# A change to a kernel

A Trainium2 kernel in raw Bass. Each change is traced through the code before it is run; then its result is given, and at the end why.

## The inputs

From the reference program:

~~~python
kernel_name = 'mk_gnn_resnorm_d2_gnn_r8_8c7efd'
~~~

The reference program's inputs, by name, type and shape:

~~~text
x: float32 [6250, 160]
src: int32 [200000]
dst: int32 [200000]
edge_attr_4: float32 [200000, 4]
edge_attr_8: float32 [200000, 8]
node_vec1: float32 [6250, 1]
L0_gnn_W_sc_s: float32 [64, 64]
L0_gnn_W_sc_v: float32 [32, 32]
L0_gnn_W1_s: float32 [64, 64]
L0_gnn_W1_v: float32 [32, 32]
L0_gnn_W2_s: float32 [96, 64]
L0_gnn_W2_v: float32 [96, 32]
L0_gnn_W3: float32 [96, 1]
L0_gnn_fcW1: float32 [8, 64]
L0_gnn_fcW2: float32 [64, 192]
L1_gnn_W1: float32 [64, 64]
L1_gnn_W2: float32 [32, 64]
L1_gnn_W3: float32 [64, 32]
L1_gnn_W4: float32 [32, 32]
L1_gnn_W5: float32 [32, 32]
L1_gnn_Ws: float32 [64, 64]
L1_gnn_Wv: float32 [32, 32]
~~~

## The kernel

This version passes the check below. Parts that the changes do not touch are left out, as marked.

~~~python
from contextlib import ExitStack
import numpy as np
import concourse.bass as bass
from concourse import mybir
ALU = mybir.AluOpType
ACT = mybir.ActivationFunctionType
F32 = mybir.dt.float32
I32 = mybir.dt.int32
BF16 = mybir.dt.bfloat16
AX = mybir.AxisListType
P = 128
NODES, EDGES = 6250, 200000
MUL0, MUL1 = 64, 32
D = MUL0 + 3 * MUL1
NY = 4
RAD, HID = 8, 64
WNUM = 2 * MUL0 + 2 * MUL1
CH = 7
CHUNK = CH * P
NCH = -(-EDGES // CHUNK)
RING = 4
assert NCH % RING == 0
TILES = NCH * CH
EPAD = TILES * P
WIN = P // NY
FRONT = (CH + 1) // 2
SPAN = FRONT * P
G = 7
NT = -(-NODES // P)
NG = NT // G
PAIRS = [(a, b) for b in range(3) for a in range(3)]
TERMS = len(PAIRS) - 1
K_HALF = TERMS * RAD
assert 2 * K_HALF <= P
STEP_EDGES = RING * CHUNK
SUB = RAD * STEP_EDGES // P
XT_RING = 3
assert NG * G == NT and NG % XT_RING == 1
LOOPS = NCH // RING
ROW = NY * D
BLOCKS = ROW // P
PIECE = 512
TOTAL_ROWS = (LOOPS - 1) * PIECE
BATCH = 5
EARLY, LATE = 2, (LOOPS - 1) // BATCH - 2
EARLY_NODES = EARLY * BATCH * PIECE // NY
assert TOTAL_ROWS >= (NODES + WIN) * NY
PROD = 2 * D
OUTS = (1 + D, D)
INV3, INV6 = 1 / np.sqrt(3.0), 1 / np.sqrt(6.0)
MIX = 1 / np.sqrt(MUL0 + MUL1)
C1 = np.sqrt(3.0 / (MUL0 + 2 * MUL1))
LIN_S, LIN_V = 1 / np.sqrt(MUL0), 1 / np.sqrt(MUL1)
NEIGHBORS = 10.0
EPS = 1e-5
TURN = 2 * np.pi
TURN_HI = 6.28125
TURN_MID = float(np.float32(TURN - TURN_HI))
TURN_LO = float(TURN - TURN_HI - TURN_MID)
ROUND = 1.5 * 2.0**23
PI_IN = 3.1415925
def split_in_three(nc, dve, value, rest, parts):
    nc.vector.tensor_copy(parts[:, 0, :], value)
    dve.drain()
    nc.vector.tensor_tensor(rest, value, parts[:, 0, :], ALU.subtract)
    dve.drain()
    nc.vector.tensor_copy(parts[:, 1, :], rest)
    dve.drain()
    nc.vector.tensor_tensor(rest, rest, parts[:, 1, :], ALU.subtract)
    dve.drain()
    return nc.vector.tensor_copy(parts[:, 2, :], rest)
def store_parts(eng, keep, i, b, parts, stored):
    eng.dma_start(keep["radial_parts"].rearrange("(l a p j) -> l p a j", a=3, p=P, j=SUB)[
        bass.ds(i * 3 + b, 1)].rearrange("l p a j -> (l p) a j"), parts).then_inc(stored, 16)
def load_and_embed(nc, io, keep):
    with ExitStack() as ctx:
        def sb(name, shape, dt=F32):
            return ctx.enter_context(nc.sbuf_tensor(name, shape, dt))
        def sem(name):
            return ctx.enter_context(nc.semaphore(name))
# ... lines 81 to 84 left out
        map0_scale = sb("map0_scale", [P, BLOCKS, 1])
        dst_int = sb("dst_int", [P, TILES], I32)
        dst_chunks = sb("dst_chunks", [NCH // 2, 2, CHUNK], I32)
        warm = sb("warm", [P, 1])
        raw = sb("first_raw", [P, 2 * SUB])
        rest = sb("first_rest", [P, 2 * SUB])
        parts = sb("first_parts", [P, 3, 2 * SUB], BF16)
        fc1_rows = sb("fc1_rows", [P, 2 * HID])
        fc1_masks = sb("fc1_masks", [P, 3])
        fc1_rest = sb("fc1_rest", [P, 2 * HID])
        fc1_parts = sb("fc1_parts", [P, 3, 2 * HID], BF16)
        range_rows = sb("range_rows", [NCH // 2, 2, 2], I32)
        least = sb("least", [P, 2, 2 * LOOPS])
        banks = ctx.enter_context(nc.psum_tensor("embed_banks", [P, G, 512], F32))
        embed_in = sem("embed_in")
        embed_scaled = sem("embed_scaled")
        weights_in = sem("weights_in")
        attr_in = sem("attr_in")
        xt_in = [sem(f"xt_in_slot{h}_") for h in range(XT_RING)]
        embedded = sem("embedded")
        rows_out = sem("rows_out")
        self_out = sem("self_out")
        rows_stored = sem("rows_stored")
        zeros_made = sem("zeros_made")
        chunks_in = sem("chunks_in")
        ranges_made = sem("ranges_made")
        ranges_stored = sem("ranges_stored")
        ranges_in = sem("ranges_in")
        dst_in = sem("dst_in")
        src_in = sem("src_in")
        raw_in = sem("first_raw_in")
        split = sem("first_split")
        parts_stored = sem("first_parts_stored")
        block = ctx.enter_context(nc.Block())
        weights = (("map0", keep["map0"]), ("map0_scale", map0_scale), ("fc1_rows", fc1_rows), ("fc1_masks", fc1_masks), ("fc2", keep["fc2"]),
                   ("window_nodes", keep["window_nodes"]), ("identity", keep["identity"]),
                   ("harmonic_mask", keep["harmonic_mask"]))
        @block.sync
        def _(sp):
            def load_columns(g):
                h, cols = g % XT_RING, slice(g * (G * P), (g + 1) * (G * P))
                sp.dma_start(xt_a[:, h, :], io["x_t"][0:P, cols]).then_inc(xt_in[h], 16)
                sp.dma_start(xt_b[:, h, :], io["x_t"][P:D, cols]).then_inc(xt_in[h], 16)
            def clear(k):
                rows = keep["total0"][k * (BATCH * PIECE):(k + 1) * (BATCH * PIECE), :]
                sp.dma_start(rows.rearrange("(k p r) f -> p k (r f)", p=P, r=PIECE // P),
                             keep["zeros"][:].unsqueeze(1).broadcast_to([P, BATCH, PIECE // P * D])
                             ).then_inc(keep["early_zeros"], 16)
            sp.dma_start(embed_a[:], io["embed_a"]).then_inc(embed_in, 16)
            sp.dma_start(embed_b[:], io["embed_b"]).then_inc(embed_in, 16)
            load_columns(0)
            sp.dma_start(keep["attr"][:], io["attr"]).then_inc(attr_in, 16)
            load_columns(1)
            load_columns(2)
            for name, place in weights:
                sp.dma_start(place[:], io[name]).then_inc(weights_in, 16)
            for i in range(2):
                sp.dma_start(raw[:, i * SUB:(i + 1) * SUB], io["radial"][i]).then_inc(raw_in, 16)
            for g in range(XT_RING, NG):
                sp.wait_ge(embedded, (g - XT_RING + 1) * G)
                load_columns(g)
            sp.wait_ge(split, 1)
            for i in range(2):
                for b in range(3):
                    store_parts(sp, keep, i, b, parts[:, :, i * SUB:(i + 1) * SUB], parts_stored)
            sp.wait_ge(zeros_made, 1)
            clear(0)
            sp.wait_ge(rows_stored, 16 * NG)
            for k in range(1, EARLY):
                clear(k)
            sp.wait_ge(parts_stored, 32 * 3)
        @block.tensor
        def _(pe):
            pe.wait_ge(embed_scaled, 2)
            def embed_group(g, i, h):
                pe.wait_ge(xt_in[h], i * 32 + 32)
                for t in range(G):
                    pe.wait_ge(self_out, g * G + (t + 1))
                    out = banks[:, t, 0:2 * D].rearrange("p (a f) -> p a f", a=2)
                    cols = slice(t * P, t * P + P)
                    pe.matmul(out[:, :, 0:P], xt_a[:, h, cols], embed_a[:], start=True, stop=True)
                    pe.matmul(out[:, :, P:], xt_b[:, h, cols], embed_b[:], start=True, stop=True).then_inc(embedded, 1)
            with pe.Fori(0, NG // XT_RING) as i:
                for h in range(XT_RING):
                    embed_group(i * XT_RING + h, i, h)
            embed_group(NG - 1, NG // XT_RING, 0)
        @block.scalar
        def _(act):
            act.wait_ge(zeros_made, 1)
            nc.scalar.activation(warm[:], keep["zeros"][:, 0:1], ACT.Copy)
            act.wait_ge(attr_in, 16)
            with act.Fori(0, NG) as g:
                for t in range(G):
                    n = g * G + t
                    act.wait_ge(embedded, n + 1)
                    nc.scalar.activation(keep["rows"][:, bass.ds(n, 1), :].rearrange("p t f -> p (t f)"),
                                         banks[:, t, 0:D], ACT.Copy, scale=keep["attr"][:, bass.ds(n, 1)]
                                         ).then_inc(rows_out, 1)
                act.wait_ge(rows_out, g * G + G)
                act.dma_start(keep["src_table"].rearrange("(t p) f -> p t f", p=P)[:, bass.ds(g * G, G), :],
                              keep["rows"][:, bass.ds(g * G, G), :]).then_inc(rows_stored, 16)
            act.wait_ge(rows_stored, 16 * NG)
        @block.vector
        def _(dve):
# ... lines 189 to 191 left out
            dve.wait_ge(embed_in, 32)
            nc.vector.tensor_scalar(embed_a[0:MUL0], embed_a[0:MUL0], float(LIN_S), None, ALU.mult)
            nc.vector.tensor_scalar(embed_a[MUL0:], embed_a[MUL0:], float(LIN_V), None,
                                    ALU.mult).then_inc(embed_scaled, 1)
            nc.vector.tensor_scalar(embed_b[:], embed_b[:], float(LIN_V), None, ALU.mult).then_inc(embed_scaled, 1)
            dve.wait_ge(chunks_in, 16)
            nc.vector.tensor_reduce(range_rows[:, :, 0], dst_chunks[:], AX.X, ALU.min)
            nc.vector.tensor_reduce(range_rows[:, :, 1], dst_chunks[:], AX.X, ALU.max).then_inc(ranges_made, 1)
            dve.wait_ge(attr_in, 16)
            def take_self(groups):
                with dve.Fori(*groups) as g:
                    for t in range(G):
                        n = g * G + t
                        dve.wait_ge(rows_out, n + 1)
                        nc.vector.tensor_scalar(keep["sc"][:, bass.ds(n, 1), :].rearrange("p t f -> p (t f)"),
                                                banks[:, t, D:2 * D], keep["attr"][:, bass.ds(n, 1)], None,
                                                ALU.mult).then_inc(self_out, 1)
            take_self((0, 2))
            dve.wait_ge(raw_in, 32)
            split_in_three(nc, dve, raw[:], rest[:], parts).then_inc(split, 1)
            take_self((2, 3))
            dve.wait_ge(ranges_in, 16)
# ... lines 214 to 223 left out
            for first, then in ((1 / P, -(P - 1) / (2 * P)), (1.0, ROUND), (1.0, -ROUND)):
                dve.drain()
                nc.vector.tensor_scalar(least[:, at, 0:LOOPS], least[:, at, 0:LOOPS], first, then, ALU.mult, ALU.add)
            dve.drain()
            nc.vector.tensor_copy(keep["ready"][:], least[:, at, 0:LOOPS])
# ... lines 229 to 232 left out
            dve.wait_ge(weights_in, 16 * len(weights))
            nc.vector.tensor_scalar(keep["fc2"][:], keep["fc2"][:], float(1 / np.sqrt(HID)), None, ALU.mult)
            split_in_three(nc, dve, fc1_rows[:], fc1_rest[:], fc1_parts)
            dve.drain()
            nc.vector.tensor_scalar(fc1_rows[:], fc1_parts[:, 0, :], fc1_masks[:, 0:1], None, ALU.mult)
            dve.drain()
            nc.vector.scalar_tensor_tensor(fc1_rows[:], fc1_parts[:, 1, :], fc1_masks[:, 1:2], fc1_rows[:],
                                           ALU.mult, ALU.add)
            dve.drain()
            nc.vector.scalar_tensor_tensor(keep["fc1"][:], fc1_parts[:, 2, :], fc1_masks[:, 2:3], fc1_rows[:],
                                           ALU.mult, ALU.add)
            nc.vector.tensor_tensor(keep["map0"][:], keep["map0"][:],
                                    map0_scale[:].broadcast_to([P, BLOCKS, OUTS[0]]), ALU.mult)
            dve.drain()
            nc.vector.tensor_scalar(keep["map0"][:, :, 0:1], keep["map0"][:, :, 0:1], 0.1, None, ALU.mult)
            take_self((5, NG))
        @block.gpsimd
        def _(pool):
            pool.dma_start(dst_chunks[:], io["dst_chunks"]).then_inc(chunks_in, 16)
            pool.dma_start(keep["src"][:], io["src"]).then_inc(src_in, 16)
            pool.dma_start(dst_int[:], io["dst"]).then_inc(dst_in, 16)
            pool.wait_ge(ranges_made, 1)
            pool.dma_start(keep["range_table"].rearrange("a (p q) -> (a p) q", q=4),
                           range_rows[:].rearrange("p a b -> p (a b)")).then_inc(ranges_stored, 16)
            pool.wait_ge(ranges_stored, 16)
            pool.dma_start(keep["ranges"][:], keep["range_table"].broadcast_to([P, 2 * NCH])).then_inc(ranges_in, 16)
            for part in range(2):
                if part == 0:
                    pool.wait_ge(embedded, 3 * G)
                else:
                    pool.wait_ge(rows_stored, 16 * NG)
                half = slice(part * (TILES // 2), (part + 1) * (TILES // 2))
                pool.dma_start(keep["y"][:, half, :], io["y"][:, half, :]).then_inc(keep["y_in"], 16)
            pool.wait_ge(src_in, 16)
            pool.wait_ge(dst_in, 16)
            pool.wait_ge(ranges_in, 16)
def sum_over_edges(nc, io, keep, layer, result=None):
    weighted = layer == 0
    table = keep["src_table"] if weighted else keep["x1_table"]
    total = keep["total0"] if weighted else keep["total1"]
    width = PROD if weighted else D
    with ExitStack() as ctx:
        def sb(name, shape, dt=F32):
            return ctx.enter_context(nc.sbuf_tensor(f"{name}{layer}", shape, dt))
        def sem(name):
            return ctx.enter_context(nc.semaphore(f"{name}{layer}"))
        def psum(name, shape):
            return ctx.enter_context(nc.psum_tensor(f"{name}{layer}", shape, F32))
        gathered = sb("gathered", [P, RING, CH, D])
        indices = sb("indices", [P, RING, CH], I32)
        spread = sb("spread", [P, 2, CH, P])
        chosen = sb("chosen", [P, 2, CH, WIN])
        base = sb("base", [P, 1])
        slab = sb("slab", [P, D])
        sums = sb("sums", [P, ROW])
        turned = sb("turned", [P, ROW])
        relus = sb("relus", [P, D])
# ... lines 290 to 295 left out
        if weighted:
            product = sb("product", [P, 2, CH, PROD])
            radial = sb("radial", [2 * K_HALF, 2, SPAN], BF16)
            raw = sb("raw", [P, SUB])
            rest = sb("rest", [P, SUB])
            parts = sb("parts", [P, 3, SUB], BF16)
            hidden = sb("hidden", [2 * HID, SPAN])
# ... lines 303 to 338 left out
        block = ctx.enter_context(nc.Block())
        node_map = keep["map0"] if weighted else keep["map1"]
        outs = OUTS[layer]
        results = map_bank[:, P:P + outs]
        banks_of = [[0, 1], [4, 5], [6], [2, 3]]
        NB = len(banks_of)
        def node_counter(eng, name):
            counter = eng.alloc_register(f"{name}{layer}")
            eng.reg_mov(counter, 0)
            return counter
        def tile_of(eng, counter):
            return eng.snap(counter, min_val=0, max_val=NT - 1)
        def if_ready(eng, i, counter, work):
            ready = eng.value_load(keep["ready"][0:1, bass.ds(i, 1)])
            tile = tile_of(eng, counter)
            with eng.If(ready > tile):
                work(tile)
                eng.reg_add(counter, counter, 1)
        def if_begun(eng, begun, counter, work):
            first, tile = eng.snap(begun), tile_of(eng, counter)
            with eng.If(first > tile):
                work(tile)
                eng.reg_add(counter, counter, 1)
        def over_rest(eng, counter, *works):
            with eng.Fori(tile_of(eng, counter), NT) as tile:
                for work in works:
                    work(tile)
        def over_chunks(eng, step):
            with eng.Fori(0, NCH // RING - 1) as i:
                for h in range(RING):
                    step(i * RING + h, i, h)
            for h in range(RING):
                step(NCH - RING + h, NCH // RING - 1, h)
        def is_last(c, ahead):
            return isinstance(c, int) and c + ahead >= NCH
        def lap(i, h, ring):
            return i * (RING // ring) + (h // ring + 1)
        def bounds(eng, c, addressed=False):
            known = dict(min_val=0, max_val=NODES - 1) if addressed else {}
            lo = eng.value_load(keep["ranges"][0:1, bass.ds(c * 2, 1)], **known)
            hi = eng.value_load(keep["ranges"][0:1, bass.ds(c * 2 + 1, 1)], **known)
            return lo, hi
        def stage_indices(copy, c, h):
            copy(indices[:, h, :], keep["src"][:, bass.ds(c * CH, CH)]).then_inc(indices_ready, 1)
        @block.gpsimd
        def _(pool):
            def gather(c, h):
                pool.wait_ge(indices_ready, c + 1)
                pool.sem_inc(gathers_begun, 1)
                for k in range(CH):
                    pool.indirect_dma_start(
                        gathered[:, h, k, :], None, table,
                        bass.IndirectOffsetOnAxis(indices[:, h, k:k + 1], axis=0),
                    ).then_inc(rows_in[h], 16)
            for c in range(RING):
                gather(c, c)
            def gather_ahead(c, i, h):
                if is_last(c, RING):
                    return
                if weighted:
                    pool.wait_ge(w_used, (c + 1) * NB)
                else:
                    pool.wait_ge(chunk_summed, c + 1)
                gather(c + RING, h)
            over_chunks(pool, gather_ahead)
        @block.sync
        def _(sp):
            passes = sp.alloc_register(f"sp_passes{layer}")
            sp.reg_mov(passes, 0)
            if weighted:
                sp.wait_ge(keep["early_zeros"], 16 * EARLY)
            sp.dma_start(slab[:], total[0:P, :]).then_inc(slab_stored, 16)
            begun = node_counter(sp, "sp_begun")
            def load_node(tile):
                n = sp.snap(passes)
                sp.wait_ge(slab_stored, n * 16 + 16)
                sp.sem_inc(totals_complete, 1)
                sp.wait_ge(transposed, tile + 1)
                sp.dma_start(sums[:], total[0:NT * P * NY, :].rearrange("(t p d) f -> t p (d f)", p=P, d=NY)[
                    bass.ds(tile, 1)].rearrange("t p f -> p (t f)")).then_inc(sums_in, 16)
            def add_windows(c, early=False):
                lo, hi = bounds(sp, c, addressed=True)
                if early:
                    with sp.If(hi >= EARLY_NODES - WIN):
                        sp.wait_ge(zeros_in_loop, 16 * BATCH * LATE)
                        sp.sem_inc(late_rows_seen, 1)
                with sp.Fori(lo, hi + 1, WIN) as base:
                    n = sp.snap(passes)
                    rows = total[bass.ds(base * NY, P), :]
                    sp.wait_ge(slab_stored, n * 16 + 16)
                    sp.dma_start(slab[:], rows).then_inc(slab_in, 16)
                    sp.wait_ge(window_added, n + 2)
                    sp.dma_start(rows, slab[:]).then_inc(slab_stored, 16)
                    sp.reg_add(passes, passes, 1)
            def loop_step(i, early=False):
                if_ready(sp, i, begun, load_node)
                for h in range(RING):
                    add_windows(i * RING + h, early)
            if weighted:
                with sp.Fori(0, LATE) as i:
                    loop_step(i, early=True)
                sp.wait_ge(zeros_in_loop, 16 * BATCH * LATE)
            with sp.Fori(LATE if weighted else 0, LOOPS) as i:
                loop_step(i)
            over_rest(sp, begun, load_node)
            n = sp.snap(passes)
            sp.wait_ge(slab_stored, n * 16 + 16)
            sp.sem_inc(all_stored, 1)
        @block.tensor
        def _(pe):
            def make_hidden(c, i, h):
                pe.wait_ge(radial_in[h % 2], lap(i, h, 2) * 16)
                if not (isinstance(c, int) and c == 0):
                    pe.wait_ge(hid_active, c)
                pe.matmul(hid_bank[:, 0:SPAN], keep["fc1"][:], radial[:, h % 2, :],
                          start=True, stop=True).then_inc(hid_ready, 1)
# ... lines 455 to 472 left out
            def sum_window(h, n, made, count):
                pe.wait_ge(window_added, n + 1)
                pe.wait_ge(made, count + 1)
                for k in range(CH):
                    mm = pe.matmul(window[:, 0:width], spread[:, h % 2, k, :],
                                   product[:, h % 2, k, :] if weighted else gathered[:, h, k, :],
                                   start=(k == 0), stop=(k == CH - 1))
                mm.then_inc(window_ready, 1)
                pe.reg_add(passes, passes, 1)
            def sum_windows(c, i, h):
                if not weighted:
                    pe.wait_ge(rows_in[h], lap(i, h, RING) * (16 * CH))
                sum_window(h, pe.snap(passes), spread_ready, c)
                lo, hi = bounds(pe, c)
                with pe.If(hi - lo >= WIN):
                    with pe.Fori(lo + WIN, hi + 1, WIN):
                        sum_window(h, pe.snap(passes), more_spread, pe.snap(extra))
                        pe.reg_add(extra, extra, 1)
            def turn_node(tile):
                pe.wait_ge(sums_in, tile * 16 + 16)
                pe.wait_ge(results_out, tile + 1)
                for k in range(BLOCKS):
                    out = turn_bank[:, k * P:(k + 1) * P] if k < BLOCKS - 1 else map_bank[:, 0:P]
                    mm = pe.transpose(out, sums[:, k * P:(k + 1) * P], keep["identity"][:])
                mm.then_inc(transposed, 1)
            def map_node(tile):
                pe.wait_ge(turned_out, tile + 1)
                for k in range(BLOCKS):
                    mm = pe.matmul(results, turned[:, k * P:(k + 1) * P], node_map[:, k, :],
                                   start=(k == 0), stop=(k == BLOCKS - 1))
                mm.then_inc(mapped, 1)
# ... lines 504 to 509 left out
            def step(c, i, h):
                if weighted and not is_last(c, 1):
                    make_weights(c + 1)
                if weighted and not is_last(c, 2):
                    make_hidden(c + 2, i, h + 2)
                sum_windows(c, i, h)
                if h == 1:
                    if_ready(pe, i, begun, turn_node)
                if h == 2:
                    if_begun(pe, begun, done, map_node)
# ... lines 520 to 522 left out
        def _(act):
            def turn_out(tile):
                act.wait_ge(transposed, tile + 2)
                nc.scalar.copy(turned[:, 0:512], turn_bank[:])
                nc.scalar.copy(turned[:, 512:], map_bank[:, 0:P]).then_inc(turned_out, 1)
            def take_results(tile):
                act.wait_ge(mapped, tile + 1)
                if weighted:
                    nc.scalar.copy(keep["rows"][:, bass.ds(tile, 1), :].rearrange("p t f -> p (t f)"), results[:, 1:])
                    nc.scalar.copy(keep["angle"][:, bass.ds(tile, 1)], results[:, 0:1]).then_inc(results_out, 1)
                else:
                    act.wait_ge(relus_used, tile + 1)
                    nc.scalar.activation(relus[:], results, ACT.Relu).then_inc(results_out, 1)
            begun, done = node_counter(act, "act_begun"), node_counter(act, "act_done")
            act.sem_inc(results_out, 1)
            if not weighted:
                closed = node_counter(act, "act_closed")
                def close_node(tile):
                    act.wait_ge(var_ready, tile + 1)
                    nc.scalar.activation(norm[:, 1:2], norm[:, 0:1], ACT.Sqrt).then_inc(std_ready, 1)
                    act.wait_ge(normed, tile + 1)
                    act.dma_start(result.rearrange("(t p) f -> p t f", p=P)[:, bass.ds(tile, 1), :],
                                  keep["rows"][:, bass.ds(tile, 1), :]).then_inc(result_stored, 16)
                for c in range(RING):
                    stage_indices(nc.scalar.copy, c, c)
                def stage_ahead(c, i, h):
                    if not is_last(c, RING):
                        act.wait_ge(rows_in[h], lap(i, h, RING) * (16 * CH))
                        stage_indices(nc.scalar.copy, c + RING, h)
                    if h == 1:
                        if_ready(act, i, begun, turn_out)
                    if h == 2:
                        if_begun(act, begun, done, take_results)
                    if h == 3:
                        if_begun(act, begun, closed, close_node)
# ... lines 558 to 561 left out
            def load_radial(i, h):
                i, h = i + h // RING, h % RING
                if h == 0 and not isinstance(i, int):
                    act.wait_ge(parts_stored, i * 48)
                at = i * (len(PAIRS) * RAD * STEP_EDGES) + h * CHUNK
                rows = keep["radial_parts"][bass.ds(at, K_HALF * STEP_EDGES)].rearrange("(k e) -> k e", e=STEP_EDGES)
                act.dma_start(radial[:, h % 2, :],
                              rows[:, 0:2 * SPAN].rearrange("k (b e) -> b k e", b=2)).then_inc(radial_in[h % 2], 16)
            load_radial(0, 0)
            load_radial(0, 1)
            def activate(c, i, h):
                if not (isinstance(c, int) and c == 0):
                    act.wait_ge(w_ready, c * NB)
                act.wait_ge(hid_ready, c + 1)
                nc.scalar.activation(hidden[:], hid_bank[:, 0:SPAN], ACT.Silu,
                                     scale=float(1 / np.sqrt(RAD))).then_inc(hid_active, 1)
                if not is_last(c, 2):
                    load_radial(i, h + 2)
            def clear(table, at):
                return act.dma_start(table[bass.ds(at, PIECE), :].rearrange("(p r) f -> p (r f)", p=P),
                                     keep["zeros"][:])
            def loop_step(i, late=False, group=None):
                if group is not None:
                    act.dma_start(keep["x"][:, bass.ds(group * G, G), :],
                                  io["x"][:, bass.ds(group * G, G), :]).then_inc(x_in, 16)
                act.dma_start(raw[:], io["radial"].rearrange("l p j -> p l j")[:, bass.ds(i + 2, 1), :].rearrange(
                    "p l j -> p (l j)")).then_inc(raw_in, 16)
                for h in range(1, RING + 1):
# ... lines 590 to 592 left out
                    if late:
                        for k in (0, 1) if h == 1 else (h,):
                            clear(total, (i * BATCH + (EARLY * BATCH + k)) * PIECE).then_inc(zeros_in_loop, 16)
                    if h == 2:
# ... lines 597 to 603 left out
            activate(0, 0, 0)
            with act.Fori(0, LATE) as i:
                loop_step(i, late=True)
            with act.Fori(LATE, LATE + NG) as i:
                loop_step(i, group=i - LATE)
            with act.Fori(LATE + NG, LOOPS - 1) as i:
                loop_step(i)
            act.wait_ge(parts_stored, 48 * LOOPS)
# ... lines 612 to 616 left out
            act.wait_ge(next_zeros, 16 * (LOOPS - 1))
            act.wait_ge(x_in, 16 * NG)
        @block.vector
        def _(dve):
            passes = dve.alloc_register(f"dve_passes{layer}")
            dve.reg_mov(passes, 0)
            def weigh(c, i, h):
                slot, half = h % RING, h % 2
                dve.wait_ge(rows_in[slot], lap(i, h, RING) * (16 * CH))
                if not is_last(c, RING):
                    stage_indices(nc.vector.tensor_copy, c + RING, slot)
                for b, tiles in enumerate(banks_of):
                    m, pair = len(tiles), slice(tiles[0], tiles[-1] + 1)
                    dve.wait_ge(w_ready, c * NB + b + 1)
                    w = w_banks[:, b, 0:m * WNUM].rearrange("p (t w) -> p t w", t=m)
                    nc.vector.tensor_tensor(
                        product[:, half, pair, :].rearrange("p t (a f) -> p t a f", a=2)[:, :, :, 0:MUL0],
                        w[:, :, 0:2 * MUL0].rearrange("p t (a f) -> p t a f", a=2),
                        gathered[:, slot, pair, 0:MUL0].unsqueeze(2).broadcast_to([P, m, 2, MUL0]), ALU.mult)
                    for j, k in enumerate(tiles):
                        last = nc.vector.tensor_tensor(
                            product[:, half, k, :].rearrange("p (a f) -> p a f", a=2)[:, :, MUL0:D].rearrange(
                                "p a (c u) -> p a c u", c=3),
                            w[:, j, 2 * MUL0:].rearrange("p (a u) -> p a u", a=2).unsqueeze(2).broadcast_to(
                                [P, 2, 3, MUL1]),
                            gathered[:, slot, k, MUL0:D].rearrange("p (c u) -> p c u", c=3).unsqueeze(1).broadcast_to(
                                [P, 2, 3, MUL1]), ALU.mult)
                    last.then_inc(w_used, 1)
            def make_spread(c, h, first, made):
                nc.vector.scalar_tensor_tensor(
                    chosen[:, h % 2, :, :], keep["dst"][:, bass.ds(c * CH, CH)].unsqueeze(2).broadcast_to([P, CH, WIN]), first,
                    keep["window_nodes"][:].unsqueeze(1).broadcast_to([P, CH, WIN]), ALU.subtract, ALU.is_equal)
                dve.drain()
                nc.vector.tensor_tensor(
                    spread[:, h % 2, :, :].rearrange("p k (n d) -> p k n d", d=NY),
                    chosen[:, h % 2, :, :].unsqueeze(3).broadcast_to([P, CH, WIN, NY]),
                    keep["y"][:, bass.ds(c * CH, CH), :].unsqueeze(2).broadcast_to([P, CH, WIN, NY]),
                    ALU.mult).then_inc(made, 1)
            def first_spread(c, h):
                make_spread(c, h, keep["first_node"][:, bass.ds(c, 1)], spread_ready)
            def add_window(n):
                dve.wait_ge(slab_in, n * 16 + 16)
                dve.wait_ge(window_ready, n + 1)
                if not weighted:
                    nc.vector.tensor_tensor(slab[:], window[:, 0:D], slab[:], ALU.add).then_inc(window_added, 1)
                else:
                    nc.vector.scalar_tensor_tensor(slab[:], window[:, 0:D], keep["harmonic_mask"][:, 0:1],
                                                   slab[:], ALU.mult, ALU.add)
                    dve.drain()
                    nc.vector.scalar_tensor_tensor(slab[:], window[:, D:PROD], keep["harmonic_mask"][:, 1:2],
                                                   slab[:], ALU.mult, ALU.add).then_inc(window_added, 1)
                dve.reg_add(passes, passes, 1)
            def sum_windows(c, h):
                lo, hi = bounds(dve, c)
                add_window(dve.snap(passes))
                with dve.If(hi - lo >= WIN):
                    nc.vector.tensor_copy(base[:], keep["first_node"][:, bass.ds(c, 1)])
                    with dve.Fori(lo + WIN, hi + 1, WIN):
                        n = dve.snap(passes)
                        dve.drain()
                        nc.vector.tensor_scalar(base[:], base[:], float(WIN), None, ALU.add)
                        dve.drain()
                        make_spread(c, h, base[:], more_spread)
                        add_window(n)
                dve.sem_inc(chunk_summed, 1)
            if weighted:
                dve.wait_ge(keep["y_in"], 32)
            dve.sem_inc(window_added, 1)
            if weighted:
                dve.sem_inc(parts_stored, 48)
                for c in range(RING):
                    stage_indices(nc.vector.tensor_copy, c, c)
                weigh(0, 0, 0)
            first_spread(0, 0)
            def normalise_node(tile):
                row = keep["rows"][:, bass.ds(tile, 1), :].rearrange("p t f -> p (t f)")
                dve.wait_ge(results_out, tile + 2)
                nc.vector.scalar_tensor_tensor(row, row, 2.0, relus[:], ALU.mult, ALU.add).then_inc(relus_used, 1)
                dve.drain()
                nc.vector.bn_stats(stats6[:], row)
                dve.drain()
                nc.vector.bn_aggr(moments[:], stats6[:])
                dve.drain()
                nc.vector.tensor_scalar(norm[:, 0:1], moments[:, 1:2], EPS, None, ALU.add).then_inc(var_ready, 1)
                dve.wait_ge(std_ready, tile + 1)
                nc.vector.reciprocal(norm[:, 2:3], norm[:, 1:2])
                dve.drain()
                nc.vector.scalar_tensor_tensor(norm[:, 3:4], moments[:, 0:1], -1.0, norm[:, 2:3], ALU.mult, ALU.mult)
                dve.drain()
                nc.vector.tensor_scalar(row, row, norm[:, 2:3], norm[:, 3:4], ALU.mult, ALU.add).then_inc(normed, 1)
            def step(c, i, h):
                if not is_last(c, 1):
                    if weighted:
                        weigh(c + 1, i, h + 1)
                    first_spread(c + 1, h + 1)
                sum_windows(c, h)
                if weighted and h == 0 and not is_last(c, RING):
                    dve.wait_ge(raw_in, i * 16 + 16)
                    dve.wait_ge(parts_stored, i * 48 + 48)
                    split_in_three(nc, dve, raw[:], rest[:], parts).then_inc(split, 1)
                if not weighted and h == 3:
                    if_ready(dve, i, begun, normalise_node)
# ... lines 719 to 724 left out
def close_layer_0(nc, io, keep):
    with ExitStack() as ctx:
        def sb(name, shape, dt=F32):
            return ctx.enter_context(nc.sbuf_tensor(name, shape, dt))
        def sem(name):
            return ctx.enter_context(nc.semaphore(name))
        x = keep["x"]
        ang = sb("ang", [P, NT])
        turns = sb("turns", [P, NT])
        below = sb("below", [P, NT])
        angles = sb("angles", [P, 2, NT])
        sines = sb("sines", [P, 2, NT])
        sine_attr = sb("sine_attr", [P, NT])
        stats6 = sb("row_stats6", [P, G, 6])
        stats2 = sb("row_stats2", [P, G, 2])
        stats = sb("row_stats", [P, NT, 2])
        norm = sb("row_norm", [P, 4, NT])
        mid_s = sb("mid_s", [MUL0, ROW])
        mid_v = sb("mid_v", [MUL1, 3, ROW])
        end_s = sb("end_s", [MUL0, MUL0])
        end_v = sb("end_v", [MUL1, MUL1])
        map1_scale = sb("map1_scale", [P, BLOCKS, 4])
        warm = sb("warm_root", [P, 1])
        mix_banks = ctx.enter_context(nc.psum_tensor("mix_banks", [P, 2, 512], F32))
        mids_in = sem("mids_in")
        mixed = sem("mixed")
        angles_ready = sem("angles_ready")
        sines_ready = sem("sines_ready")
        var_ready = sem("row_var_ready")
        std_ready = sem("row_std_ready")
        shift_ready = sem("shift_ready")
        normed = sem("rows_normed")
        x1_stored = sem("x1_stored")
        block = ctx.enter_context(nc.Block())
        def row(place, n):
            return place[:, bass.ds(n, 1), :].rearrange("p t f -> p (t f)")
        def rows_of(place, g):
            return place[:, bass.ds(g * G, G), :].rearrange("p t f -> p (t f)")
        @block.sync
        def _(sp):
            for place, name in ((mid_s, "mid_s"), (mid_v, "mid_v"), (end_s, "end_s"), (end_v, "end_v"),
                                (map1_scale, "map1_scale")):
                sp.dma_start(place[:], io[name]).then_inc(mids_in, 16)
            with sp.Fori(0, NG) as g:
                sp.wait_ge(normed, g + 1)
                sp.dma_start(keep["x1_table"].rearrange("(t p) f -> p t f", p=P)[:, bass.ds(g * G, G), :],
                             keep["rows"][:, bass.ds(g * G, G), :]).then_inc(x1_stored, 16)
            sp.wait_ge(x1_stored, 16 * NG)
        @block.tensor
        def _(pe):
            pe.wait_ge(mids_in, 16 * 5)
            for k in range(BLOCKS):
                cols = slice(k * P, (k + 1) * P)
                pe.matmul(mix_banks[:, 0, k * MUL0:(k + 1) * MUL0], mid_s[:, cols], end_s[:], start=True, stop=True)
                for c in range(3):
                    at = (k * 3 + c) * MUL1
                    mm = pe.matmul(mix_banks[:, 1, at:at + MUL1], mid_v[:, c, cols], end_v[:], start=True, stop=True)
            mm.then_inc(mixed, 1)
        @block.scalar
        def _(act):
            act.wait_ge(angles_ready, 1)
            nc.scalar.activation(sines[:], angles[:], ACT.Sin).then_inc(sines_ready, 1)
            nc.scalar.activation(warm[:], keep["zeros"][:, 0:1], ACT.Sqrt)
            def root(g):
                act.wait_ge(var_ready, g + 1)
                at = bass.ds(g * G, G)
                nc.scalar.activation(norm[:, 1, at], norm[:, 0, at], ACT.Sqrt).then_inc(std_ready, 1)
            def normalise(g):
                act.wait_ge(shift_ready, g + 1)
                for t in range(G):
                    n = g * G + t
                    ins = nc.scalar.activation(row(keep["rows"], n), row(keep["rows"], n), ACT.Identity,
                                               bias=norm[:, 3, bass.ds(n, 1)], scale=norm[:, 2, bass.ds(n, 1)])
                ins.then_inc(normed, 1)
            with act.Fori(0, NG) as g:
                root(g)
                normalise(g)
        @block.vector
        def _(dve):
            vv = nc.vector
            vv.tensor_tensor(ang[:], keep["angle"][:], keep["attr"][:], ALU.mult)
            dve.drain()
            vv.tensor_scalar(turns[:], ang[:], float(1 / TURN), ROUND, ALU.mult, ALU.add)
            dve.drain()
            vv.tensor_scalar(turns[:], turns[:], -ROUND, None, ALU.add)
            for part in (TURN_HI, TURN_MID, TURN_LO):
                dve.drain()
                vv.scalar_tensor_tensor(ang[:], turns[:], -part, ang[:], ALU.mult, ALU.add)
            dve.drain()
            vv.tensor_scalar(below[:], ang[:], float(np.pi / 2), float(-TURN), ALU.is_gt, ALU.mult)
            vv.tensor_scalar(angles[:, 1, :], ang[:], float(np.pi / 2), None, ALU.add)
            vv.tensor_scalar(angles[:, 0, :], ang[:], PI_IN, -PI_IN, ALU.min, ALU.max)
            dve.drain()
            vv.tensor_tensor(angles[:, 1, :], angles[:, 1, :], below[:], ALU.add)
            dve.drain()
            vv.tensor_scalar(angles[:, 1, :], angles[:, 1, :], PI_IN, -PI_IN, ALU.min,
                             ALU.max).then_inc(angles_ready, 1)
            dve.wait_ge(sines_ready, 1)
            vv.tensor_tensor(sine_attr[:], sines[:, 0, :], keep["attr"][:], ALU.mult)
            dve.drain()
            def add(g):
                for part, factor, rest in ((keep["rows"], sine_attr[:, :], x), (keep["sc"], sines[:, 1, :], keep["rows"])):
                    for t in range(G):
                        n = g * G + t
                        vv.scalar_tensor_tensor(row(keep["rows"], n), row(part, n), factor[:, bass.ds(n, 1)],
                                                row(rest, n), ALU.mult, ALU.add)
                    dve.drain()
            def take_stats(g):
                for t in range(G):
                    vv.bn_stats(stats6[:, t, :], row(keep["rows"], g * G + t))
                dve.drain()
                for t in range(G):
                    vv.bn_aggr(stats2[:, t, :], stats6[:, t, :])
                dve.drain()
                at = bass.ds(g * G, G)
                vv.tensor_copy(stats[:, at, :], stats2[:])
                vv.tensor_scalar(norm[:, 0, at], stats2[:, :, 1], EPS, None, ALU.add).then_inc(var_ready, 1)
            def make_shift(g):
                at = bass.ds(g * G, G)
                dve.wait_ge(std_ready, g + 1)
                vv.reciprocal(norm[:, 2, at], norm[:, 1, at])
                dve.drain()
                vv.scalar_tensor_tensor(norm[:, 3, at], stats[:, at, 0], -1.0, norm[:, 2, at],
                                        ALU.mult, ALU.mult).then_inc(shift_ready, 1)
            add(0)
            take_stats(0)
            with dve.Fori(0, NG - 1) as g:
                add(g + 1)
                make_shift(g)
                take_stats(g + 1)
            dve.wait_ge(mixed, 1)
            vv.tensor_tensor(keep["map1"][:, :, 0:MUL0],
                             mix_banks[:, 0, 0:BLOCKS * MUL0].rearrange("p (k f) -> p k f", k=BLOCKS),
                             map1_scale[:, :, 0:1].broadcast_to([P, BLOCKS, MUL0]), ALU.mult)
            vv.tensor_tensor(keep["map1"][:, :, MUL0:].rearrange("p k (c u) -> p k c u", c=3),
                             mix_banks[:, 1, 0:BLOCKS * 3 * MUL1].rearrange("p (k c u) -> p k c u", k=BLOCKS, c=3),
                             map1_scale[:, :, 1:].unsqueeze(3).broadcast_to([P, BLOCKS, 3, MUL1]), ALU.mult)
            make_shift(NG - 1)
def build(nc, io, out):
    with ExitStack() as ctx:
        def sb(name, shape, dt=F32):
            return ctx.enter_context(nc.sbuf_tensor(name, shape, dt))
        keep = {
            "rows": sb("rows", [P, NT, D]),
            "sc": sb("self_rows", [P, NT, D]),
            "x": sb("x_rows", [P, NT, D]),
            "angle": sb("angle", [P, NT]),
            "attr": sb("node_attr", [P, NT]),
            "src": sb("edge_src", [P, TILES + CH], I32),
            "dst": sb("edge_dst", [P, TILES]),
            "y": sb("edge_y", [P, TILES, NY]),
            "ranges": sb("ranges", [P, 2 * NCH], I32),
            "first_node": sb("first_node", [P, NCH]),
# ... lines 878 to 886 left out
            "y_in": ctx.enter_context(nc.semaphore("y_in")),
            "early_zeros": ctx.enter_context(nc.semaphore("early_zeros")),
            "radial_parts": nc.dram_tensor("radial_parts", ((LOOPS + 1) * len(PAIRS) * P * SUB,), BF16,
                                           kind="Internal").ap(),
            "src_table": nc.dram_tensor("src_table", (NT * P, D), F32, kind="Internal").ap(),
            "x1_table": nc.dram_tensor("x1_table", (NT * P, D), F32, kind="Internal").ap(),
            "total0": nc.dram_tensor("total0", (TOTAL_ROWS, D), F32, kind="Internal").ap(),
            "total1": nc.dram_tensor("total1", (TOTAL_ROWS, D), F32, kind="Internal").ap(),
            "range_table": nc.dram_tensor("range_table", (1, 2 * NCH), I32, kind="Internal").ap(),
        }
        load_and_embed(nc, io, keep)
        sum_over_edges(nc, io, keep, 0)
        close_layer_0(nc, io, keep)
        sum_over_edges(nc, io, keep, 1, out)
def kernel(**inputs):
    import numpy as np
    import concourse.bacc as bacc
    from concourse.bass_utils import run_bass_kernel_spmd
    f = {name: np.asarray(a) for name, a in inputs.items()}
    def by_node(a):
        full = np.zeros((NT * P, a.shape[1]), a.dtype)
        full[:NODES] = a
        return np.ascontiguousarray(full.reshape(NT, P, -1).transpose(1, 0, 2))
    def by_edge(a, fill=0):
        full = np.full((EPAD, a.shape[1]), fill, a.dtype)
        full[:EDGES] = a
        return full
    def in_tiles(a):
        return np.ascontiguousarray(a.reshape(TILES, P, -1).transpose(1, 0, 2))
    def by_component(a):
        v = a[:, MUL0:].reshape(len(a), MUL1, 3).transpose(0, 2, 1)
        return np.concatenate([a[:, :MUL0], v.reshape(len(a), 3 * MUL1)], axis=1)
    def scalars(d):
        return slice(d * D, d * D + MUL0)
    def vectors(d, c):
        at = d * D + MUL0 + c * MUL1
        return slice(at, at + MUL1)
    def in_blocks(a):
        return np.ascontiguousarray(a.reshape(BLOCKS, P, -1).transpose(1, 0, 2))
# ... lines 926 to 941 left out
    for c in range(3):
        out = slice(1 + MUL0 + c * MUL1, 1 + MUL0 + (c + 1) * MUL1)
        a, b = (c + 1) % 3, (c + 2) % 3
        map0[vectors(1 + c, c), 0:1] = f["L0_gnn_W3"][MUL0:]
# ... lines 946 to 958 left out
    for half in range(2):
        fc1_rows[half, :, half] = np.tile(f["L0_gnn_fcW1"], (TERMS, 1))
# ... lines 961 to 992 left out
    io = {name: nc.dram_tensor(f"in_{name}", a.shape, mybir.dt.from_np(a.dtype), kind="ExternalInput").ap()
          for name, a in arrays.items()}
    out = nc.dram_tensor("out_rows", (NT * P, D), F32, kind="ExternalOutput").ap()
    build(nc, io, out)
    run = run_bass_kernel_spmd(nc, [{f"in_{name}": a for name, a in arrays.items()}], core_ids=[0])
    rows = run.results[0]["out_rows"][:NODES]
    v = rows[:, MUL0:].reshape(NODES, 3, MUL1).transpose(0, 2, 1)
    return np.concatenate([rows[:, :MUL0], v.reshape(NODES, 3 * MUL1)], axis=1)
~~~

## The check

Each version is built for the chip and then run in the instruction-level simulator with its race detector on. The run must end, and the outputs must be finite and agree with the reference within bounds. A version can fail by a data race, a semaphore race, a deadlock, NaN or inf, wrong values, a read of memory that it has not written, or a refusal by the build. The simulator fills memory that was never written with NaN and refuses most reads of bytes that still belong to an earlier tile.

## Change 1, to the kernel above

~~~diff
--- before.py
+++ after.py
@@ -112,6 +112,7 @@
         ranges_in = sem("ranges_in")
         dst_in = sem("dst_in")
         src_in = sem("src_in")
+        y_front_in = sem("y_front_in")
         raw_in = sem("first_raw_in")
         split = sem("first_split")
         parts_stored = sem("first_parts_stored")
@@ -152,6 +153,7 @@
             sp.wait_ge(rows_stored, 16 * NG)
             for k in range(1, EARLY):
                 clear(k)
+            sp.dma_start(keep["y"][:, TILES // 2:, :], io["y"][:, TILES // 2:, :]).then_inc(keep["y_in"], 16)
             sp.wait_ge(parts_stored, 32 * 3)
         @block.tensor
         def _(pe):
@@ -256,13 +258,9 @@
                            range_rows[:].rearrange("p a b -> p (a b)")).then_inc(ranges_stored, 16)
             pool.wait_ge(ranges_stored, 16)
             pool.dma_start(keep["ranges"][:], keep["range_table"].broadcast_to([P, 2 * NCH])).then_inc(ranges_in, 16)
-            for part in range(2):
-                if part == 0:
-                    pool.wait_ge(embedded, 3 * G)
-                else:
-                    pool.wait_ge(rows_stored, 16 * NG)
-                half = slice(part * (TILES // 2), (part + 1) * (TILES // 2))
-                pool.dma_start(keep["y"][:, half, :], io["y"][:, half, :]).then_inc(keep["y_in"], 16)
+            pool.wait_ge(embedded, 3 * G)
+            pool.dma_start(keep["y"][:, 0:TILES // 2, :], io["y"][:, 0:TILES // 2, :]).then_inc(y_front_in, 16)
+            pool.wait_ge(y_front_in, 16)
             pool.wait_ge(src_in, 16)
             pool.wait_ge(dst_in, 16)
             pool.wait_ge(ranges_in, 16)
@@ -680,7 +678,7 @@
                         add_window(n)
                 dve.sem_inc(chunk_summed, 1)
             if weighted:
-                dve.wait_ge(keep["y_in"], 32)
+                dve.wait_ge(keep["y_in"], 16)
             dve.sem_inc(window_added, 1)
             if weighted:
                 dve.sem_inc(parts_stored, 48)
@@ -750,6 +748,7 @@
         mixed = sem("mixed")
         angles_ready = sem("angles_ready")
         sines_ready = sem("sines_ready")
+        self_weighted = sem("self_weighted")
         var_ready = sem("row_var_ready")
         std_ready = sem("row_std_ready")
         shift_ready = sem("shift_ready")
@@ -796,9 +795,19 @@
                     ins = nc.scalar.activation(row(keep["rows"], n), row(keep["rows"], n), ACT.Identity,
                                                bias=norm[:, 3, bass.ds(n, 1)], scale=norm[:, 2, bass.ds(n, 1)])
                 ins.then_inc(normed, 1)
-            with act.Fori(0, NG) as g:
+            def weigh_self(g):
+                for t in range(G):
+                    n = g * G + t
+                    ins = nc.scalar.activation(row(keep["sc"], n), row(keep["sc"], n), ACT.Copy,
+                                               scale=sines[:, 1, bass.ds(n, 1)])
+                ins.then_inc(self_weighted, 1)
+            weigh_self(0)
+            with act.Fori(0, NG - 1) as g:
+                weigh_self(g + 1)
                 root(g)
                 normalise(g)
+            root(NG - 1)
+            normalise(NG - 1)
         @block.vector
         def _(dve):
             vv = nc.vector
@@ -823,12 +832,14 @@
             vv.tensor_tensor(sine_attr[:], sines[:, 0, :], keep["attr"][:], ALU.mult)
             dve.drain()
             def add(g):
-                for part, factor, rest in ((keep["rows"], sine_attr[:, :], x), (keep["sc"], sines[:, 1, :], keep["rows"])):
-                    for t in range(G):
-                        n = g * G + t
-                        vv.scalar_tensor_tensor(row(keep["rows"], n), row(part, n), factor[:, bass.ds(n, 1)],
-                                                row(rest, n), ALU.mult, ALU.add)
-                    dve.drain()
+                for t in range(G):
+                    n = g * G + t
+                    vv.scalar_tensor_tensor(row(keep["rows"], n), row(keep["rows"], n), sine_attr[:, bass.ds(n, 1)],
+                                            row(x, n), ALU.mult, ALU.add)
+                dve.drain()
+                dve.wait_ge(self_weighted, g + 1)
+                vv.tensor_tensor(rows_of(keep["rows"], g), rows_of(keep["rows"], g), rows_of(keep["sc"], g), ALU.add)
+                dve.drain()
             def take_stats(g):
                 for t in range(G):
                     vv.bn_stats(stats6[:, t, :], row(keep["rows"], g * G + t))
~~~

### Trace

1. The hunks, in order.
 - `load_and_embed`: new semaphore `y_front_in`.
 - Sync queue: a load of the back half of `keep["y"]`, incrementing `y_in` by 16.
 - Pool queue: the two-part loop becomes one front-half load on `y_front_in`, with a wait for 16. The pool wait on `rows_stored` goes.
 - `sum_over_edges`: the `y_in` wait drops from 32 to 16.
 - `close_layer_0`: new semaphore `self_weighted`.
 - Scalar queue: `weigh_self(g)` scales `keep["sc"]` in place by `sines[:, 1, n]`; the loop is peeled.
 - Vector queue: `add(g)` keeps its first seven ops, drains, waits on `self_weighted`, and adds `sc` with one `tensor_tensor` over seven rows.

2. Sizes. NCH = ceil(200000/896) = 224, TILES = 1568, TILES // 2 = 784. The front load covers 0..783 and the back load 784..1567, so together they cover `y`. Each row is 784*4*4 = 12544 contiguous bytes per partition, far from any descriptor limit. Both are plain fp32 copies, legal on the sync and pool queues.

3. `y_in` count. The only increment left is the sync DMA, `then_inc(keep["y_in"], 16)`. The reader does `dve.wait_ge(keep["y_in"], 16)`, so the full count of one DMA is awaited. Two DMAs no longer share the semaphore, so no partial sums can meet the wait.

4. Who orders the front half before `make_spread`? `pool.wait_ge(y_front_in, 16)` holds pool until the data has landed, and pool then reaches the end of the block. `keep["src"]` is handed over in the same way: `pool.wait_ge(src_in, 16)` stands in the first block, and the vector queue reads `src` in the next with no semaphore. The front half therefore rests on the join at the block's end, and the wait precedes that join.

5. Does removing the pool wait on `rows_stored` leave anything loose? The scalar queue still ends with `act.wait_ge(rows_stored, 16 * NG)` and sync waits for 112 (NG = 7) too. The src table is thus complete before the block ends. The new sync DMA comes after that wait, and nothing awaited in the first block depends on it. The pool wait on `embedded` for 21 remains, and the tensor queue reaches 49 without needing `y`. Neither a stall nor a race comes from this half of the change.

6. `close_layer_0`, semaphore counts. Scalar: `weigh_self(0)` gives 1; trip g=0 does `weigh_self(1)` giving 2, then `root(0)` waits `var_ready` 1. Vector: `add(0)` waits 1, `take_stats(0)` gives `var_ready` 1, then `add(1)` waits 2 and `make_shift(0)` waits `std_ready` 1. The scalar queue needs only `var_ready` 1 for `root(0)`, already given. Middle trip g=3: scalar gives 5, vector `add(4)` waits 5. Last trip g=5: scalar gives 7, vector `add(6)` waits 7, then `take_stats(6)` gives `var_ready` 7. The peeled `root(6)` meets it, the vector queue's final `make_shift(6)` waits `std_ready` 7 and gives `shift_ready` 7, and `normalise(6)` gives `normed` 7. Sync waits on `normed` up to 7. No cycle appears.

7. Values. The old second pass computed sc * cos + rows; the new one computes `sc` * cos on the scalar queue and adds it. `ACT.Copy` with a `[P, 1]` scale is already used in the first block as `scale=keep["attr"][:, bass.ds(n, 1)]`. Any extra rounding is of fp32 size. `rows_of` was already defined, and both its operands span G*D = 7*160 = 1120 contiguous elements. In and out coincide exactly in the `tensor_tensor`. The drain before it orders the first pass's writes to `rows`.

8. Overlap across queues. `normalise(g)` writes rows of group g while the vector queue's `take_stats(g + 1)` and `add(g + 2)` touch groups g+1 and g+2, so they are disjoint. `sc` group g is written by the scalar queue, then read by the vector queue after `self_weighted` g+1. The increment is on the seventh activation of a group; ScalarE is a strict FIFO by the Trainium skill's TensorE page, and `normed` is counted likewise. `sc` itself was written in the first block, long before.

9. Who writes `sines[:, 1, n]` before `weigh_self` reads it? The scalar queue itself: `nc.scalar.activation(sines[:], angles[:], ACT.Sin).then_inc(sines_ready, 1)`. Next on that queue is `nc.scalar.activation(warm[:], keep["zeros"][:, 0:1], ACT.Sqrt)`, then `weigh_self(0)` with `scale=sines[:, 1, bass.ds(n, 1)]`, n = 0. Is there a wait or drain between write and read? The only `wait_ge` on `sines_ready` is on the vector queue. The scalar queue's earlier wait is `angles_ready`, before the Sin. `root(0)` waits on `var_ready`, but only after `weigh_self(0)` and `weigh_self(1)`.

10. Does FIFO order close that? The Trainium skill's VectorE page warns that program order on one engine does not make a read-after-write safe, and names a ScalarE accumulator output used as the next op's `scale` as read stale. The same page reports that the semaphore or one intervening DVE op removed the stale read on silicon. Here a one-element Sqrt on `warm` intervenes, but it touches neither `sines` nor a semaphore, so it adds no declared ordering. The Trainium skill does not say that an intervening ScalarE op is a guarantee.

11. Was this dependence present before? Previously only the vector queue read `sines`, after `dve.wait_ge(sines_ready, 1)`. The scalar queue's other reads of computed scalars, `norm[:, 2, ...]` and `norm[:, 3, ...]`, follow `act.wait_ge(shift_ready, g + 1)`. The same-engine read in step 9 is new and stands without a wait. The first 14 activations (groups 0 and 1) read `sines` this way. From trip g=1 on, the scalar queue has waited on `var_ready`, which the vector queue gives only after its own `sines_ready` wait, so later reads are ordered indirectly.

12. Weighing. The `y` half is sound on its counts, and the self-weighting counts balance. What remains is one read-after-write on the scalar queue, `sines` from Sin to `weigh_self(0)`, with no wait and no drain. The values would probably still come out right in simulation, so the race detector should be what meets it first. The residual doubt is whether the detector accepts order within the scalar queue with an op in between. The forecast is a data race on `sines`.

Verdict before the run: it fails with a data race (chance of passing: 21 in 100).

### Result

The version failed with a data race.

~~~text
RaceCondition: Single-core race (core 0)
READ(sines) without proper synchronization with prior op WRITE(sines) which is Activation instruction #1029, but this READ is only synchronized with Activation instructions through #1028.
Prior Instruction I-3830 : ACT Activation wait:S[angles_ready]>=1 out=[dt.float32@sines_set:[[98, 128], [1, 98]]] in=[dt.float32@angles_set:[[98, 128], [1, 98]], 0, 1, 0] func=ActivationFunctionType.Sin  update:S[sines_ready]++1
Current Instruction I-3832 : ACT Activation out=[dt.float32@self_rows_set:[[7840, 128], [1, 160]]] in=[dt.float32@self_rows_set:[[7840, 128], [1, 160]], 0, dt.float32@sines_set+49:[[98, 128], [1, 1]], 0] func=ActivationFunctionType.Copy 
~~~

## Trying a fix

Step 9 found this fault. I-3830, Activation #1029, is the Sin; I-3832 is the first Copy of `weigh_self(0)`, with scale at `sines_set+49`, which is `sines[:, 1, 0]` as NT = 49. Its ordering stops at #1028. The scalar queue needs its own wait on `sines_ready`.

~~~diff
--- before.py
+++ after.py
@@ -802,4 +802,5 @@
                                                scale=sines[:, 1, bass.ds(n, 1)])
                 ins.then_inc(self_weighted, 1)
+            act.wait_ge(sines_ready, 1)
             weigh_self(0)
             with act.Fori(0, NG - 1) as g:
~~~

The Sin itself increments `sines_ready`, so the wait holds every self-weighting until `sines` is written. The Sin stands ahead of the wait and needs only `angles_ready`, so no cycle arises; the vector queue's wait on the same count takes nothing from it. A fault hidden behind the first, in the split load of `y` or the handover of `sc`, is the remaining risk. Both counts balance, so a pass is likely. Chance of passing: 92 in 100.

The patched version passed the check.

The run confirms that the wait on `sines_ready` removes the race and that no second fault stops the check; the patched version was not run on a chip. The patch cures the fault, since the wait counts the Sin's own increment. It gives up only the start of the first Copy before the Sin completes and keeps the whole change. The wait could also stand just before the Sqrt on `warm`.

## Why change 1 failed

Off TensorE, a queue's order is not completion: a compute operation that reads what an earlier one on the same queue wrote needs something that orders it after that write's completion. That can be a wait on the write's semaphore, a drain between the two, as `dve.drain()` does on the vector queue, or a wait for work that itself follows the write, as `var_ready` does from trip g=1 on. The race detector's message shows the rule for this pair, and the VectorE page that step 10 names reports the hazard between VectorE ops and for a ScalarE accumulator output. Before the change, `dve.wait_ge(sines_ready, 1)` protected the only reader.

For the chip, that page says that a semaphore or one intervening DVE op removes the stale read. Here one small Sqrt intervenes and the value is an ordinary output, so whether this pair reads stale on a chip is unclear.

The trace in hindsight. The forecast was right, by the right cause. Step 9 decided it by asking who orders the Sin before `weigh_self(0)`, and step 11 named what protected the old code; both hold. The result settles the doubt in steps 10 and 12: an intervening activation gives no order that the detector accepts. The patched version stopped on nothing in the `y` loads or the `self_weighted` counts, as steps 3 to 6 concluded. Steps 4 and 5 rested on the join at the block's end, which is inferred from how `src` is handed over.

To carry over. When work moves to another engine, list each operand that the new engine itself wrote earlier and look for a wait on that write's semaphore, a drain, or a wait for work that follows the write; the old reader's wait on another queue does not by itself cover it.
